# A change to a kernel

A Trainium2 kernel in raw Bass. Each change is traced through the code before it is run; then its result is given, and at the end why.

## The inputs

From the reference program:

~~~python
kernel_name = 'mk_adaln_ffn_d1_seqx_r8_5de5d0'
~~~

The reference program's inputs, by name, type and shape:

~~~text
x: float32 [32, 32, 256]
cond_2048: float32 [32, 256]
L0_cond_ada_w: float32 [256, 1536]
L0_cond_ada_b: float32 [1536]
L0_cond_qkv_w: float32 [256, 6144]
L0_cond_qkv_b: float32 [6144]
L0_cond_out_w: float32 [2048, 256]
L0_cond_out_b: float32 [256]
L0_cond_ffn_w1: float32 [256, 1024]
L0_cond_ffn_b1: float32 [1024]
L0_cond_ffn_w2: float32 [1024, 256]
L0_cond_ffn_b2: float32 [256]
L0_ffn_w1: float32 [1024, 256]
L0_ffn_g1: float32 [256]
L0_ffn_w2: float32 [1024, 256]
L0_ffn_g2: float32 [256]
L0_ffn_w3: float32 [256, 1024]
L0_ffn_g3: float32 [1024]
~~~

## The kernel

This version passes the check below. Parts that the changes do not touch are left out, as marked.

~~~python
from contextlib import ExitStack
import concourse.bass as bass
from concourse import mybir
F32 = mybir.dt.float32
F32R = mybir.dt.float32r
BF16 = mybir.dt.bfloat16
F16 = mybir.dt.float16
FP8 = mybir.dt.float8e4
ALU = mybir.AluOpType
ACT = mybir.ActivationFunctionType
AX = mybir.AxisListType
P = 128
# ... lines 13 to 46 left out
def adaln_bitffn(nc, x, cond, ada_w, ada_b, qkv_w, qkv_b, out_w, out_b, ffn_w1, ffn_b1, ffn_w2, ffn_b2,
                 w1, g1, w2, g2, w3, g3, out):
    NB, TB, D = x.shape
# ... lines 50 to 58 left out
    MLP = ffn_w1.shape[1]
# ... lines 60 to 63 left out
    NQ = T // QT
# ... lines 65 to 73 left out
    TERN_UNITS = (3, 5, 6)
# ... lines 75 to 91 left out
    with ExitStack() as ctx:
# ... lines 93 to 127 left out
        xa = sb("xa", [P, 2, D])
# ... lines 129 to 193 left out
        hqt_bf = [(qt_bf[:, b].rearrange("p s j t -> p (s j) t"), hqt_odd[:, b]) for b in range(NQ)]
# ... lines 195 to 198 left out
        late_xa = at("late_xa", [P, 2, D], F32, floor.where["w_hi0"] + 8 * MLP)
# ... lines 200 to 203 left out
        late_gb = at("late_gb", [P, 2, D], F32, floor.where["w_lo0"] + 8 * MLP)[:, :, :]
# ... lines 205 to 212 left out
        ada_bias = xa[:, 0, :]
# ... lines 214 to 216 left out
        proj_banks, att_banks, wide_banks = [ctx.enter_context(nc.psum_tensor(name, [P, 2, 512], F32))
                                             for name in ("proj_banks", "att_banks", "wide_banks")]
        proj_bank, att_bank, wide_bank = [[pair[:, i, :] for i in range(2)] for pair in (proj_banks, att_banks, wide_banks)]
# ... lines 220 to 229 left out
        row_rec = att_bank[1][:, 512 - 2 * HG:512]
        side = wide_bank[1]
        END_Z = [(b, t, c) for b in (NQ - 2, NQ - 1) for t in range(2) for c in range(2)]
        end_z_banks = [(proj_bank, att_bank, wide_bank)[i % 3] for i in range(len(END_Z))]
        end_ffn1_bank = (att_bank[1], att_bank[0])
        end_half_bank = ((out_bank, wide_bank[0]), proj_bank)
        end_turn_bank = wide_bank[1]
        end_last_bank = (att_bank, (wide_bank[1], turn_bank))
        end_rows = [bank[:, 0:D] for bank in (out_bank, turn_bank)]
        end_sum = (end_rows[0], late_xa[:, 1, :])
# ... lines 240 to 330 left out
        bias_made = sem("bias_made")
# ... lines 332 to 360 left out
        last_mm = sem("last_mm")
# ... lines 362 to 365 left out
        mid_scaled = sem("mid_scaled")
# ... lines 367 to 506 left out
        def _(pe):
# ... lines 508 to 520 left out
            def qk_unit(u, h, late=None):
# ... lines 522 to 531 left out
                elif u > 0 and h == 0:
                    pe.wait_ge(shifted, u)
                elif u > 0:
                    pe.wait_ge(v_kept, 2 * u)
                for s in range(2):
                    cols = [slice(c * CH + (s * KD + k) * HW + r * P, c * CH + (s * KD + k) * HW + (r + 1) * P)
# ... lines 538 to 555 left out
            def first_qk_unit(u):
                Q = quarter(u)
                pe.wait_ge(x1_hi_made, Q + 1)
                qk_unit(u, 0, ("rhs", (x1_lo_made, Q + 1)))
            def v_unit(u, t):
# ... lines 561 to 564 left out
                tok = slice(t * P, (t + 1) * P)
                cols = [slice(SLOT + k * GC, SLOT + (k + 1) * GC) for k in range(KD)]
# ... lines 567 to 569 left out
            def score(u):
                pe.wait_ge(qk_kept, 2 * HG * (u + 1))
                pe.wait_ge(v_kept, 2 * u + 1)
                for t in range(2):
                    for h in range(HG):
                        cols = slice((t * HG + h) * TB, (t * HG + h + 1) * TB)
                        for j in range(BPT):
                            tok = slice(t * P + j * TB, t * P + (j + 1) * TB)
# ... lines 578 to 580 left out
            def attend(u):
# ... lines 582 to 588 left out
                elif u in TERN_UNITS:
                    pe.wait_ge(tern_kept, 2 * TERN_UNITS.index(u) + 2)
                elif u == NU - 1:
                    pe.wait_ge(shifted, NU)
                    pe.wait_ge(v_kept, 2 * NU)
                elif u > HALF:
# ... lines 595 to 597 left out
                    elif u % 2 == 1 and u > HALF + 1:
# ... lines 599 to 601 left out
                for t in range(2):
                    for h in range(HG):
                        for j in range(BPT):
                            r = slice(j * TB, (j + 1) * TB)
# ... lines 606 to 609 left out
            def out_proj(u, t):
                g, Q, j = group(u), quarter(u), u % 2
                if t == 0:
# ... lines 613 to 616 left out
                    elif j == 0 and u > HALF:
# ... lines 618 to 649 left out
            def x_turn(Q):
                pe.wait_ge(xn_ready, 2 * (Q + 1))
                if Q > 0:
                    pe.wait_ge(x1_lo_made, Q)
                    pe.wait_ge(x1_scaled, 1)
                if Q == NQ - 1:
                    pe.wait_ge(abs_read, 1)
                for k in range(KD):
                    for j in range(2):
                        mm = pe.transpose(turn_bank[:, k * QT + j * P:k * QT + (j + 1) * P],
                                          xn[:, j, k * P:(k + 1) * P], ident[:, :])
                mm.then_inc(x_turned, 1)
# ... lines 662 to 669 left out
            def tern_turn(p):
                pe.wait_ge(tern_ready, p + 1)
                if p == 0:
                    pe.wait_ge(ident_h_made, 1)
                else:
                    pe.wait_ge(tern_kept, 2 * p)
                pe.wait_ge(at_lo_made, 2 * TERN_UNITS[p])
                for b in range(2):
                    dst = wide_bank[b][:, :].bitcast(F16)
                    for m in range(MT):
                        c0 = b * MLP + m * P if TERN_ORDER[p] == 2 else m * D + b * P
                        mm = pe.transpose(dst[:, m * P:(m + 1) * P], tern[p % 2][:, c0:c0 + P], ident_h[:, :])
                    mm.then_inc(tern_turned, 1)
# ... lines 683 to 691 left out
            def end_x2_turn(b, t):
                pe.wait_ge(xn2_ready, 2 * b + t + 1)
                pe.wait_ge(at_lo_made, 2 * NU)
                for k in range(KD):
                    mm = pe.transpose(att_bank[t][:, k * P:(k + 1) * P], xn2[:, t, k * P:(k + 1) * P], ident[:, :])
                mm.then_inc(x2_turned, 1)
            def ffn1(b, tiles, banks=wide_bank, end=False):
                if tiles[0] == 0:
# ... lines 700 to 703 left out
                    elif b >= 1:
                        pe.wait_ge(h_ready, 4 * b)
                for m in tiles:
# ... lines 707 to 709 left out
                    cols = slice(m * P, (m + 1) * P)
# ... lines 711 to 716 left out
            def ffn2(b, t):
# ... lines 718 to 722 left out
                tok = slice(t * P, (t + 1) * P)
# ... lines 724 to 730 left out
            def late_ffn2(b, t, j):
# ... lines 732 to 735 left out
                tok = slice(t * P, (t + 1) * P)
# ... lines 737 to 743 left out
            def end_ffn2(b, j, t):
# ... lines 745 to 747 left out
                elif j == 0:
# ... lines 749 to 751 left out
                tok = slice(t * P, (t + 1) * P)
# ... lines 753 to 757 left out
            def q_turn(b, t, bank=turn_bank, xg=xg, alone=False, free=False):
# ... lines 759 to 768 left out
                elif t == 1 and not alone:
# ... lines 770 to 788 left out
            def end_z(i):
# ... lines 790 to 792 left out
                if not earlier:
                    if end_z_banks[i] is wide_bank:
                        pe.wait_ge(gelu_done, MT * (NQ - 1))
                    elif end_z_banks[i] is att_bank:
# ... lines 797 to 800 left out
            def hq_turn(b, t, rows, bank=turn_bank):
# ... lines 802 to 805 left out
                elif bank is turn_bank:
# ... lines 807 to 813 left out
            def last_product(b, t, dst, cols, rows):
                pe.wait_ge(hq_kept, 2 * b + t + 1)
                for m in range(MT):
                    mm = pe.matmul(dst[:, cols], rows[:, m, :], w3t[:, m, :], start=(m == 0), stop=(m == MT - 1))
                mm.then_inc(last_mm, 1)
            def last_of_pair(a, b, t):
                pe.wait_ge(gelu_done, MT * b + 6)
                last_product(a, t, wide_bank[0], slice(t * D, (t + 1) * D), hqt_bf[a][t])
            def keep_running(n, bank=att_bank[1], of=ident[:, :]):
                for i in range(n):
                    pe.matmul(bank[:, 0:P], of, of, start=True, stop=True)
            def keep_wide(n):
                pe.matmul(att_bank[1][:, 0:n * P].rearrange("p (r c) -> p r c", r=n), filler,
                          filler.unsqueeze(1).broadcast_to([P, n, P]), start=True, stop=True)
            pe.wait_ge(filler_made, 1)
            keep_wide(4)
            keep_wide(1)
            pe.wait_ge(ident_made, 2)
            pe.wait_ge(cond_in, 16)
            for k in range(KD):
                mm = pe.transpose(proj_bank[0][:, k * NB:(k + 1) * NB], cond_rows[:, k * P:(k + 1) * P], ident[0:NB, 0:NB])
            mm.then_inc(turned0, 1)
            keep_wide(2)
            pe.wait_ge(cols_made, 1)
            ada_cols(proj_bank[1], 0, ada1_in, (KD, KD + 1), ADA_COPIES)
            pe.wait_ge(bias_in, 48)
            pe.transpose(att_bank[0][:, 0:NBIAS], bias_rows, ident[0:NBIAS, 0:NBIAS]).then_inc(turned0, 1)
            x_turn(0)
            ada_cols(out_bank, 0, ada1_in, range(KD), ADA_COPIES)
            keep_wide(1)
            keep_wide(4)
            opening_qk()
            for u in range(HALF):
                if u > 0 and u % 2 == 0:
                    first_qk_unit(u)
                elif u > 1:
                    qk_unit(u, 0)
                if u > 0:
# ... lines 852 to 860 stand in the diff
                qk_unit(u, 2)
                if u > 1:
                    attend(u - 1)
                qk_unit(u, HG - 1)
                v_unit(u, 0)
                v_unit(u, 1)
                if u in (2, 4, 5):
                    tern_total((2, 4, 5).index(u))
# ... lines 869 to 881 stand in the diff
                    qk_unit(u, 0)
                qk_unit(u, 1)
                attend(u - 1)
                qk_unit(u, 2)
                qk_unit(u, 3)
                v_unit(u, 0)
                v_unit(u, 1)
                score(u)
                if a >= 0:
                    q_turn(a, 0)
                out_proj(u - 1, 0)
                if a >= 0:
                    pe.wait_ge(at_lo_made, 2 * u)
                    z_product(a, 0, 0)
                out_proj(u - 1, 1)
                if a >= 0:
                    q_turn(a, 1)
                    z_product(a, 0, 1)
                u = u + 1
                qk_unit(u, 0)
                if a >= 0:
                    z_product(a, 1, 0)
                qk_unit(u, 1)
                if a >= 0:
                    z_product(a, 1, 1)
                qk_unit(u, 2)
                qk_unit(u, 3)
                if b >= 0:
                    x2_turn(b)
                attend(u - 1)
                v_unit(u, 0)
# ... lines 913 to 915 left out
                if u < NU - 1:
# ... lines 917 to 926 left out
                    if a >= 0:
                        last_of_pair(a, b, 0)
                        hq_turn(a, 1, h_tiles[1], att_bank[0])
# ... lines 930 to 938 left out
            out_proj(NU - 2, 1)
            pe.wait_ge(at_lo_made, 2 * (NU - 1))
            ffn1(a, range(0, 3))
            attend(NU - 1)
            ffn1(a, range(3, 6))
            for t in range(2):
                out_proj(NU - 1, t)
            hq_turn(a - 1, 0, h_tiles[0])
            ffn1(a, range(6, MT))
            for t in range(2):
                for j in range(2):
                    late_ffn2(a, t, j)
            for t in range(2):
                end_x2_turn(b, t)
            for j in (2, 3):
                for t in range(2):
                    late_ffn2(a, t, j)
            hq_turn(a - 1, 1, h_tiles[1])
            ffn1(b, range(MT), end_ffn1_bank, True)
            for t in range(2):
                end_ffn2(b, 0, t)
            q_turn(a, 0, wide_bank[0], late_xg, free=True)
            for t in range(2):
                end_ffn2(b, 1, t)
            q_turn(a, 1, wide_bank[1], late_xg, free=True)
            end_z(0)
            end_z(1)
            for t in range(2):
                for j in (2, 3):
                    end_ffn2(b, j, t)
            end_z(2)
            end_z(3)
            pe.wait_ge(h_ready, 4 * a + 2)
            for t in range(2):
                last_product(a - 1, t, att_bank[0], slice(t * D, (t + 1) * D), hqt_bf[a - 1][t])
            pe.wait_ge(end_added, 2)
            keep_running(5)
            q_turn(b, 0, out_bank)
            q_turn(b, 1, turn_bank, alone=True)
            pe.wait_ge(mid_scaled, 2)
            end_z(4)
            end_z(5)
            end_z(6)
            end_z(7)
            for n in (2, 3, 4):
                keep_running(4, turn_bank)
                pe.wait_ge(h_ready, 4 * b + n)
            half_cols = (hqt_bf[b][0], late_hqt[1])
            def end_last(t):
                pe.wait_ge(h_ready, 4 * b + 4)
                last_product(a, t, end_last_bank[0][t], slice(0, D), (late_hqt[0], hqt_bf[a][0])[t])
            def end_hq_turn(t, bank):
                pe.wait_ge(late_rounded, t + 1)
                pe.wait_ge(h_ready, 4 * b + 2)
                for m in range(MT):
                    mm = pe.transpose(bank[:, :].bitcast(F16)[:, m * P:(m + 1) * P],
                                      rounded(late_hw[t][:, m * P:(m + 1) * P]), ident_h[:, :])
                mm.then_inc(hq_turned, 1)
            def half_turn(t, i):
                pe.wait_ge(hq_rounded, 2 * (NQ - 2) + 2 * t + i + 1)
                pe.wait_ge(q_kept, 2 * NQ)
                pe.wait_ge(h_ready, 4 * b + 4)
                for m in range(MT // 2):
                    c0 = (i * MT // 2 + m) * P
                    mm = pe.transpose(end_half_bank[t][i][:, 0:D].bitcast(F16)[:, m * P:(m + 1) * P],
                                      rounded(late_weighted[:, t, c0:c0 + P]), ident_h[:, :])
                mm.then_inc(half_turned, 1)
            def half_product(t, i):
                if t == 1 and i == 1:
                    pe.wait_ge(half_kept_dve, 1)
                else:
                    pe.wait_ge(half_kept, 2 * t + i + 1)
                if i == 0:
                    pe.wait_ge(hq_kept, 2 * b)
                for m in range(i * MT // 2, (i + 1) * MT // 2):
                    mm = pe.matmul(end_last_bank[1][t][:, 0:D], half_cols[t][:, m, :], w3t[:, m, :],
                                   start=(m == 0), stop=(m == MT - 1))
                if i == 1:
                    mm.then_inc(last_mm, 1)
# ... lines 1018 to 1027 stand in the diff
                half_product(0, i)
            for i in range(2):
                half_product(1, i)
        @block.vector
        def _(dve):
            own = Count(startup_steps)
            steps = Count(ffn_steps)
            def after(n):
                dve.wait_ge(startup_steps, n)
            def ffn_after(n):
                dve.wait_ge(ffn_steps, n)
            dve.memset(filler, 1.0).then_inc(filler_made, 1)
            dve.wait_ge(ident_made, 2)
            dve.tensor_copy(ident_h[:, :], ident[:, :]).then_inc(ident_h_made, 1)
            def x_stats(i):
                dve.wait_ge(x_in[i], 16)
                for t in (2 * i, 2 * i + 1):
                    n = own.up(dve.bn_stats(bn[:, t, :], xin[:, t, :]))
                for t in (2 * i, 2 * i + 1):
                    after(n)
                    dve.bn_aggr(mv[:, t, :], bn[:, t, :]).then_inc(var_ready, 1)
                dve.wait_ge(var_ready, 2 * i + 2)
                dve.tensor_scalar(var_eps[:, 2 * i:2 * i + 2], mv[:, 2 * i:2 * i + 2, 1], LN_EPS, None,
                                  ALU.add).then_inc(eps_added, 1)
            def x_norm(Q):
                dve.wait_ge(rstd_ready, Q + 1)
                if Q > 0:
                    dve.wait_ge(x_turned, Q)
                for t in range(2):
                    i = 2 * Q + t
                    dve.tensor_scalar(xn[:, t, :], xin[:, i, :], mv[:, i, 0:1], rstd[:, i:i + 1], ALU.subtract,
                                      ALU.mult).then_inc(xn_ready, 1)
# ... lines 1060 to 1075 left out
            def ada_part(i, n, src, scale, copies=1):
                cols = slice(KD, 2 * KD) if scale else slice(0, KD)
# ... lines 1078 to 1095 left out
            def low_qk(c):
                s = slice(c * CH, (c + 1) * CH)
# ... lines 1098 to 1114 left out
            def split_qk(g, c):
                s = slice(c * CH, (c + 1) * CH)
                dve.wait_ge(qkw_in[c], 32 * (g + 1))
                if g >= 2:
                    dve.wait_ge(projected, NPROJ * (g + 4) + 2 * (c + 1))
                dve.tensor_copy(w_hi[g % 2][:, s], stage[:, s]).then_inc(qk_hi, 1)
# ... lines 1121 to 1151 left out
            def keep_v(u, t):
                dve.wait_ge(projected, NPROJ * u + HG + t + 1)
                dve.wait_ge(bv_in[u % 2], 16 * (1 + u // HALF))
                if u > 0:
                    dve.wait_ge(attended, 2 * u - 1 + t)
                else:
                    dve.wait_ge(cols_made, 2)
                dve.tensor_tensor(v_sb[:, t, :], proj_bank[t][:, :], bv_row[:, u % 2, :], ALU.add).then_inc(v_kept, 1)
# ... lines 1160 to 1166 left out
                dve.tensor_tensor(scores[:, :, :], src, row_max[:, :].unsqueeze(2).broadcast_to([P, 2 * HG, TB]),
                                  ALU.subtract).then_inc(shifted, 1)
            def softmax_sum(u):
                dve.wait_ge(exp_done, u + 1)
                dve.tensor_reduce(row_sum[:, :], scores[:, :, :], AX.X, ALU.add).then_inc(sum_ready, 1)
                dve.wait_ge(sum_ready, u + 1)
                dve.reciprocal(row_rec, row_sum[:, :]).then_inc(rec_ready, 1)
            def softmax_scale(u):
                sc = scores[:, :, :]
                dve.wait_ge(rec_ready, u + 1)
                dve.tensor_tensor(sc, sc, row_rec.unsqueeze(2).broadcast_to([P, 2 * HG, TB]),
                                  ALU.mult).then_inc(normed, 1)
                dve.wait_ge(normed, u + 1)
                dve.transpose(probs_t[:, :, :], sc).then_inc(probs_turned, 1)
            def softmax_norm(u):
                softmax_sum(u)
                softmax_scale(u)
            def at_turn(u, p):
                dve.wait_ge(attended, 2 * u + 2)
                dve.transpose(att_from(u, p), attended_rows(u, p)).then_inc(at_turned, 1)
            def at_low(u, p):
                dve.wait_ge(at_hi_made, 2 * u + p + 1)
                dve.tensor_tensor(att_to(at_lo, p), att_from(u, p), att_to(at_hi, p).bitcast(F32),
                                  ALU.subtract).then_inc(at_lo_made, 1)
            def attention_tail(u):
                if u > 0:
                    for p in range(2):
                        at_turn(u - 1, p)
                    keep_v(u, 0)
                    for p in range(2):
                        at_low(u - 1, p)
# ... lines 1198 to 1204 stand in the diff
                    dve.wait_ge(acc_done, NQ)
                    if b > 0:
# ... lines 1207 to 1212 stand in the diff
                dve.wait_ge(res_done, b + 1)
                stats = [steps.up(dve.bn_stats(bn2[:, t, :], xa[:, t, :])) for t in range(2)]
                for t in range(2):
                    ffn_after(stats[t])
                    dve.bn_aggr(mv2[:, t, :], bn2[:, t, :]).then_inc(var2_ready, 1)
            def x2_norm(b, xa=xa):
                dve.wait_ge(rstd2_ready, b + 1)
                for t in range(2):
                    dve.tensor_scalar(xn2[:, t, :], xa[:, t, :], mv2[:, t, 0:1], rstd2[:, t:t + 1], ALU.subtract,
                                      ALU.mult).then_inc(xn2_ready, 1)
            def x2_scale(b):
                dve.wait_ge(x2_turned, b + 1)
                d4 = x2.rearrange("p k (b t) -> p k b t", b=QB)
                s4 = turn_bank[:, :].rearrange("p (k b t) -> p k b t", k=KD, b=QB)
                dve.tensor_tensor(d4, s4, conditions(3 * KD, b), ALU.mult).then_inc(x2_scaled, 1)
                dve.wait_ge(x2_scaled, b + 1)
                dve.tensor_tensor(d4, d4, conditions(2 * KD, b), ALU.add).then_inc(x2_ready, 1)
            def x2_low(b, n, src=x2, tok=slice(0, QT)):
                dve.wait_ge(x2_hi_made, n)
                dve.tensor_tensor(x1_lo[:, b, :, tok], src[:, :, tok], x1_hi[:, b, :, tok].bitcast(F32),
                                  ALU.subtract).then_inc(x2_lo_made, 1)
            def end_x2_scale(b):
                d4 = [late_x2[:, :, t * P:(t + 1) * P].rearrange("p k (b t) -> p k b t", b=BPT) for t in range(2)]
                for t in range(2):
                    dve.wait_ge(x2_turned, b + t + 1)
                    s4 = att_bank[t][:, 0:KD * P].rearrange("p (k b t) -> p k b t", k=KD, b=BPT)
                    dve.tensor_tensor(d4[t], s4, conditions(3 * KD, b, BPT, t * BPT), ALU.mult).then_inc(x2_scaled, 1)
                for t in range(2):
                    dve.wait_ge(x2_scaled, b + t + 1)
                    dve.tensor_tensor(d4[t], d4[t], conditions(2 * KD, b, BPT, t * BPT), ALU.add).then_inc(x2_ready, 1)
                for t in range(2):
                    dve.wait_ge(x2_ready, b + t + 1)
                    tok = slice(t * P, (t + 1) * P)
                    dve.tensor_copy(x1_hi[:, b, :, tok], late_x2[:, :, tok]).then_inc(x2_hi_made, 1)
                for t in range(2):
                    x2_low(b, b + t + 1, late_x2, slice(t * P, (t + 1) * P))
            def ffn_residual(b, bank=turn_bank, xa=xa, gate=gate2):
# ... lines 1250 to 1254 left out
                dve.tensor_tensor(xa[:, :, :], xa[:, :, :], gb, ALU.add).then_inc(xc_ready, 1)
            def quantise_weigh(b, t, xa=xa, xg=xg):
                dve.wait_ge(xc_ready, b + 1)
                return steps.up(dve.tensor_tensor(xg[:, t], xa[:, t, :].unsqueeze(1).broadcast_to([P, 2, D]),
# ... lines 1259 to 1277 left out
            def end_quantise(b, xa, xg, first):
                dve.wait_ge(xc_ready, b + 1)
                dve.tensor_tensor(xg, xa[:, :, :].unsqueeze(2).broadcast_to([P, 2, 2, D]),
# ... lines 1281 to 1308 left out
            def last_add(b, t):
                dve.wait_ge(bias_made, b + 1)
                dve.wait_ge(end_gated, t + 1)
                dve.tensor_tensor(end_sum[t], end_rows[t], late_xa[:, t, :], ALU.add).then_inc(end_added, 1)
# ... lines 1313 to 1334 left out
            def last_product(b):
                dve.wait_ge(rms_ready, 2 * b + 2)
                return steps.up(dve.tensor_tensor(qmax[:, :, :], amax[:, :, :],
                                                  rms[:, :].unsqueeze(2).broadcast_to([P, 2, 2]), ALU.mult))
# ... lines 1339 to 1358 left out
            def hidden(b, t, c, banks=wide_bank, h=h_tiles):
                cols = slice(c * MC, (c + 1) * MC)
                dve.wait_ge(deq_made, 2 * b + t + 1)
                dve.wait_ge(silu_done, 4 * b + 2 * t + c + 1)
                dve.scalar_tensor_tensor(h[t][:, cols], banks[1][:, :], deq[:, b % 2, t, 1:2], swish[:, cols],
                                         ALU.mult, ALU.mult).then_inc(h_ready, 1)
# ... lines 1365 to 1378 left out
                dve.tensor_scalar(hdeq[:, b % 2, t:t + 1], hqmax[:, b % 2, t:t + 1], 0.5 / 127.0 / QUANT_CAP, alpha[:, 2:3], ALU.mult,
                                  ALU.mult).then_inc(hdeq_made, 1)
            def hidden_round(b, t, maximum):
                ffn_after(steps.up(hidden_scales(b, t, maximum)))
                dve.tensor_scalar(h_tiles[t], h_tiles[t], hqscale[:, b % 2, t:t + 1], ROUND, ALU.mult, ALU.add).then_inc(hq_rounded, 1)
            def output(b, t, src):
                tile = xin[:, 2 * b + t, :]
                dve.wait_ge(x_again[b], 16)
                dve.wait_ge(hdeq_made, 2 * b + t + 1)
                dve.scalar_tensor_tensor(tile, src, hdeq[:, b % 2, t:t + 1], tile, ALU.mult, ALU.add).then_inc(out_ready, 1)
            def outputs(b, bank=wide_bank[0]):
                dve.wait_ge(last_mm, 2 * b + 2)
                for t in range(2):
                    output(b, t, bank[:, t * D:(t + 1) * D])
            x_stats(0)
            x_norm(0)
            dve.wait_ge(cols_made, 2)
            opening_x()
            for u in range(HALF):
                if u == 0:
                    x_stats(1)
                    x_norm(1)
                    for t in range(2):
                        keep_v(0, t)
                    softmax_shift(0)
                else:
                    softmax_norm(u - 1)
                if u == 1:
                    x1_make(1)
                elif u in (2, 4):
                    if u == 2:
# ... lines 1410 to 1415 stand in the diff
                elif u == 6:
                    tern_make(2, n)
                elif u == 7:
                    tern_ratio()
                    split_v(2)
                    split_qk(3, 0)
# ... lines 1422 to 1440 stand in the diff
                u, b, a = HALF + 2 * q, q - 1, q - 2
                if a >= 0:
                    ffn_residual(a)
                    dve.wait_ge(g_scaled, 2)
                    weighed = [quantise_weigh(a, t) for t in range(2)]
                for p in range(2):
                    at_turn(u - 1, p)
                if a >= 0:
                    ffn_after(weighed[0])
                    quantise_round(a, 0, quantise_amax(0))
                    ffn_after(weighed[1])
                if a == 0:
                    keep_v(u, 0)
                    for p in range(2):
                        at_low(u - 1, p)
                    softmax_shift(u)
                    quantise_deq(a, 0)
                    quantise_round(a, 1, quantise_amax(1))
                elif a == 1:
                    maxima = quantise_amax(1)
                    at_low(u - 1, 0)
                    keep_v(u, 0)
                    at_low(u - 1, 1)
                    quantise_round(a, 1, maxima)
                    softmax_shift(u)
                    quantise_deq(a, 0)
                else:
                    if q == 0:
                        split_v(3)
                    keep_v(u, 0)
                    for p in range(2):
# ... lines 1472 to 1487 stand in the diff
                    hidden(a, 1, 0)
                u = u + 1
                if b >= 0:
                    x2_norm(b)
                if a < 0:
                    softmax_sum(u - 1)
                softmax_scale(u - 1)
                if a >= 0:
                    hidden(a, 1, 1)
                if b >= 0:
                    x2_scale(b)
                for p in range(2):
                    at_turn(u - 1, p)
                keep_v(u, 0)
                for p in range(2):
# ... lines 1503 to 1510 stand in the diff
                        hidden_round(a, 0, hidden_max(a, 0, h_tiles[0]))
                        hidden_deq(a, 0)
                    softmax_norm(u)
                    if a >= 0:
                        dve.wait_ge(g_weighed, 2 * a + 2)
                        hidden_round(a, 1, hidden_max(a, 1, h_tiles[1]))
                        hidden_deq(a, 1)
                        outputs(a)
                else:
                    softmax_norm(u)
                    dve.wait_ge(g_weighed, 2 * a + 1)
                    maximum = hidden_max(a, 0, h_tiles[0])
                    for p in range(2):
                        at_turn(u, p)
                    for p in range(2):
                        at_low(u, p)
                    hidden_round(a, 0, maximum)
                    dve.wait_ge(g_weighed, 2 * a + 2)
                    maximum = hidden_max(a, 1, h_tiles[1])
            a, b = NQ - 2, NQ - 1
            def h_low(b, j):
# ... lines 1532 to 1538 stand in the diff
            h_low(a, 2)
            h_low(a, 3)
            end_x2_scale(b)
            hidden_deq(a - 1, 0)
            ffn_residual(a, proj_bank[0])
            def between():
                hidden_deq(a - 1, 1)
                h_low(b, 0)
            end_quantise(a, xa, late_xg[:, :, :, :], between)
            for j in range(1, MT // 2):
                h_low(b, j)
            half = [slice(i * MC, (i + 1) * MC) for i in range(2)]
            def scale_last(t, inverse):
                dve.wait_ge(hrms_ready, 2 * b + t + 1)
                ffn_after(inverse)
                dve.tensor_scalar(hqscale[:, b % 2, t:t + 1], hqrec[:, b % 2, t:t + 1], 127.0, hrms[:, b % 2, t:t + 1],
                                  ALU.mult, ALU.min).then_inc(hq_scaled, 1)
            def round_last(t):
                dve.wait_ge(hq_scaled, 2 + t + 1)
                for i in range(2):
                    dve.tensor_scalar(late_weighted[:, t, half[i]], late_weighted[:, t, half[i]], hqscale[:, b % 2, t:t + 1],
                                      ROUND, ALU.mult, ALU.add).then_inc(hq_rounded, 1)
            end_hidden(0, late_h)
            end_hidden(1, late_h)
            for t in range(2):
                last_gate(b, t)
                last_add(b, t)
                last_weigh(t)
            maxima = last_amax()
            inverse = last_inverse(maxima)
            last_scale(b, inverse)
            last_round(b)
            product = last_product(b)
# ... lines 1572 to 1606 left out
            for i, src in enumerate((*end_last_bank[0], *end_last_bank[1])):
                dve.wait_ge(last_mm, 2 * a + i + 1)
                output(a + i // 2, i % 2, src[:, 0:D])
        @block.scalar
        def _(act):
# ... lines 1612 to 1615 left out
            def load_table(function):
                act.activation(table_dump[:, :], ident[:, 0:1], function).then_inc(table_loaded, 1)
# ... lines 1618 to 1629 left out
            def acc_keep(Q):
# ... lines 1631 to 1634 left out
                act.copy(xa[:, :, :], out_bank[:, :].rearrange("p (i d) -> p i d", i=2)).then_inc(acc_kept, 1)
            def high_qk(g, c):
                s = slice(c * CH, (c + 1) * CH)
# ... lines 1638 to 1667 left out
            def high_f2():
                act.wait_ge(f2_in, 16)
                act.wait_ge(tern_turned, 4)
                for j in range(2):
                    m = slice(j * MT // 2, (j + 1) * MT // 2)
# ... lines 1673 to 1676 left out
            def gelu(b, pair, banks=wide_bank):
# ... lines 1678 to 1686 left out
                for m in (2 * pair, 2 * pair + 1):
                    act.activation(hf(m)[:, 0, :], banks[pair % 2][:, (m % 2) * QT:(m % 2 + 1) * QT], ACT.Gelu,
# ... lines 1689 to 1694 left out
            def square(b, t, xa=xa, others=None):
# ... lines 1696 to 1700 left out
                act.activation(dump[:, 0:D], xa[:, t, :], ACT.Square, accum_out=sq_sum[:, t:t + 1]).then_inc(sq_ready, 1)
# ... lines 1702 to 1709 left out
            def scale_rows():
                act.wait_ge(rows_in, 16 * 4)
                act.activation(g12_row[:, :, :], g12_row[:, :, :], ACT.Copy, scale=QUANT_CAP).then_inc(g_scaled, 1)
                act.wait_ge(g3_in, 16)
                act.activation(g3_row[:, :], g3_row[:, :], ACT.Copy, scale=QUANT_CAP).then_inc(g_scaled, 1)
            def keep_q(b, t, bank=turn_bank):
                act.wait_ge(q_turned, 2 * b + t + 1)
                act.activation(qt_bf[:, b, t, :, :], bank[:, t * D:(t + 1) * D].bitcast(F16).rearrange(
                    "p (j t) -> p j t", j=2 * KD), ACT.Copy, bias=-ROWS).then_inc(q_kept, 1)
# ... lines 1719 to 1743 left out
            def keep_hq(b, t, dst, bank=turn_bank):
                act.wait_ge(hq_turned, 2 * b + t + 1)
                act.activation(dst, bank[:, :].bitcast(F16).rearrange("p (m t) -> p m t", m=MT), ACT.Copy,
                               bias=-ROWS).then_inc(hq_kept, 1)
            act.wait_ge(ident_made, 2)
            load_table(ACT.Exp)
# ... lines 1750 to 1752 left out
            act.copy(bias_cols[:, :], att_bank[0][:, 0:NBIAS]).then_inc(cols_made, 1)
# ... lines 1754 to 1758 left out
            for u in range(HALF):
                if u in (1, 4, 6):
                    exponent(u - 1)
                for h in ((1, 0, 2, 3) if u == 1 else range(HG)):
                    if u - 1 in TERN_UNITS and h < 2:
                        tern_keep(TERN_UNITS.index(u - 1), h)
# ... lines 1765 to 1769 left out
                    elif u == 2 and h == 1:
# ... lines 1771 to 1780 left out
                elif u == 2:
                    tern_abs(1)
                elif u == 3:
                    tern_abs(2)
                elif u == 4:
                    high_f1()
                elif u == 7:
# ... lines 1788 to 1790 left out
                    act.activation(alpha_q[:, :], alpha[:, :], ACT.Copy, scale=0.5 / 127.0 / QUANT_CAP).then_inc(ln_done, 1)
                    load_table(ACT.Exp)
# ... lines 1793 to 1796 left out
            for q in range(NQ):
                u, b, a = HALF + 2 * q, q - 1, q - 2
                if a >= 0:
                    load_table(ACT.Exp)
                for h in range(HG):
# ... lines 1802 to 1805 left out
                    elif h >= 2:
# ... lines 1807 to 1810 left out
                    keep_q(a, 0)
                exponent(u)
                if a >= 0:
                    load_table(ACT.Silu)
                    silu(a, 0, 0)
                    keep_q(a, 1)
                    silu(a, 0, 1)
                if q == 0:
                    acc_keep(NQ - 1)
                u = u + 1
                keep_qk(u, 0)
                if a >= 0:
                    silu(a, 1, 0)
                keep_qk(u, 1)
                if a >= 0:
                    silu(a, 1, 1)
                keep_qk(u, 2)
                if a >= 0:
                    load_table(ACT.Exp)
                keep_qk(u, 3)
                if a >= 0:
                    square_hidden(a, 0)
                if q == 0:
                    high_wo(3)
                if b >= 0:
                    x2_high(b)
                for p in range(2):
                    at_high(u - 1, p)
                if a >= 0:
                    square_hidden(a, 1)
                exponent(u)
                if b < 0:
# ... lines 1843 to 1849 stand in the diff
                        for p in range(2):
                            at_high(u, p)
                    gelu(b, 1)
                    h_high(b, 1)
                    if 0 <= a and u < NU - 1:
                        keep_hq(a, 0, hqt_bf[a][0])
                    gelu(b, 2)
                    h_high(b, 2)
                    if u == NU - 1:
                        keep_hq(a, 0, hqt_bf[a][0])
                    gelu(b, 3)
                    h_high(b, 3)
                    if 0 <= a and u < NU - 1:
                        keep_hq(a, 1, hqt_bf[a][1], att_bank[0])
            a, b = NQ - 2, NQ - 1
            keep_hq(a - 1, 1, hqt_bf[a - 1][1])
            gelu(b, 0, end_ffn1_bank)
            for t in range(2):
                square(a, t)
            gelu(b, 1, end_ffn1_bank)
            h_high(b, 0)
            gelu(b, 2, end_ffn1_bank)
            h_high(b, 1)
            gelu(b, 3, end_ffn1_bank)
            load_table(ACT.Silu)
            keep_q(a, 0, wide_bank[0])
            h_high(b, 2)
            h_high(b, 3)
            def late_round(t):
                act.wait_ge(hq_scaled, t + 1)
                act.activation(late_hw[t], late_hw[t], ACT.Identity, scale=hqscale[:, a % 2, t:t + 1],
                               bias=round_col[:, :]).then_inc(late_rounded, 1)
            def keep_half(t, i):
                act.wait_ge(half_turned, 2 * t + i + 1)
                act.activation((hqt_bf[b][0], late_hqt[1])[t][:, i * MT // 2:(i + 1) * MT // 2, :],
                               end_half_bank[t][i][:, 0:D].bitcast(F16).rearrange("p (m t) -> p m t", m=MT // 2), ACT.Copy,
                               bias=-ROWS).then_inc(half_kept, 1)
            def round_tile():
                act.wait_ge(q_scaled, 2)
                for i in range(2):
                    act.activation(xg[:, 1, i, :], xg[:, 1, i, :], ACT.Identity, scale=qscale[:, 1, i:i + 1],
                                   bias=round_col[:, :]).then_inc(q_rounded_act, 1)
            end_silu(0)
            end_silu(1)
            keep_q(a, 1, wide_bank[1])
            square_hidden(a, 0, late_h, 6)
            end_square(b, 0, 5)
            end_silu(2)
# ... lines 1898 to 1904 stand in the diff
                               scale=hdeq[:, (a - 1) % 2, t:t + 1]).then_inc(mid_scaled, 1)
            round_tile()
            keep_q(b, 0, out_bank)
            keep_q(b, 1, turn_bank)
            end_silu(4)
            end_silu(5)
            end_silu(6)
            square_hidden(a, 1, late_h, 8)
            end_silu(7)
            square_hidden(b, 0, None, 8)
            late_round(0)
            square_hidden(b, 1, None, 8)
            late_round(1)
            keep_hq(a, 0, late_hqt[0][:, :, :])
            keep_hq(a, 1, hqt_bf[a][0], end_turn_bank)
            keep_half(0, 0)
            keep_half(0, 1)
            keep_half(1, 0)
        @block.gpsimd
        def _(pool):
            pool.memset(ident[:, :], 0.0).then_inc(ident_made, 1)
            pool.wait_ge(ident_made, 1)
            pool.affine_select(out=ident[:, :], in_=ident[:, :], compare_op=ALU.not_equal, fill=1.0, base=0,
                               pattern=[[-1, P]], channel_multiplier=1).then_inc(ident_made, 1)
            pool.memset(minus_half[:, :], -0.5).then_inc(const_made, 1)
            pool.memset(round_col[:, :], ROUND).then_inc(const_made, 1)
            pool.memset(ones[:, :], 1.0).then_inc(const_made, 1)
            pool.wait_ge(const_made, 3)
            def inv_sqrt(dst, src, made):
                pool.tensor_tensor(dst, src, minus_half[:, 0:src.shape[1]], ALU.pow).then_inc(made, 1)
            def x_rstd(i):
                pool.wait_ge(eps_added, i + 1)
                inv_sqrt(rstd[:, 2 * i:2 * i + 2], var_eps[:, 2 * i:2 * i + 2], rstd_ready)
            def low_half(g, c):
                s = slice(c * CH, (c + 1) * CH)
# ... lines 1940 to 1955 left out
            def low_f2():
                for j in range(2):
                    m = slice(j * MT // 2, (j + 1) * MT // 2)
# ... lines 1959 to 1961 left out
            def accumulate(Q):
# ... lines 1963 to 1966 left out
                pool.tensor_tensor(xa[:, :, :], xa[:, :, :], rows, ALU.add).then_inc(acc_biased, 1)
                pool.wait_ge(acc_biased, Q + 1)
                pool.tensor_tensor(xa[:, :, :], xa[:, :, :], gate1[:, :, :], ALU.mult).then_inc(gate1_read, 1)
                pool.wait_ge(gate1_read, Q + 1)
                tiles = xin[:, 2 * Q:2 * Q + 2, :]
                pool.tensor_tensor(tiles, tiles, xa[:, :, :], ALU.add).then_inc(acc_done, 1)
# ... lines 1973 to 1983 left out
            def ffn_bias(b, xa=xa, gb=gb):
                pool.wait_ge(gb_made, b + 1)
                pool.wait_ge(xn2_ready, 2 * b + 2)
                pool.tensor_tensor(xa[:, :, :], xa[:, :, :], gb, ALU.add).then_inc(bias_made, 1)
            def h_low(b, j):
                m = slice(2 * j, 2 * j + 2)
# ... lines 1990 to 2057 left out
            def end_weigh(i, dst, h):
                q, t, c = END_Z[i]
                cols = slice(c * MC, (c + 1) * MC)
# ... lines 2061 to 2064 left out
            gate_bias(b, gate1, late_gb)
            rms_of_both(a)
            pool.wait_ge(h_lo_dve, 6)
            ffn_bias(b, late_xa, late_gb)
# ... lines 2069 to 2077 left out
            pool.wait_ge(mid_scaled, 2)
            pool.tensor_tensor(xin[:, 2 * (a - 1):2 * a, :], xin[:, 2 * (a - 1):2 * a, :], late_gb, ALU.add).then_inc(mid_ready, 1)
# ... lines 2080 to 2104 left out
~~~

## The check

Each version is built for the chip and then run in the instruction-level simulator with its race detector on. The run must end, and the outputs must be finite and agree with the reference within bounds. A version can fail by a data race, a semaphore race, a deadlock, NaN or inf, wrong values, a read of memory that it has not written, or a refusal by the build. The simulator fills memory that was never written with NaN and refuses most reads of bytes that still belong to an earlier tile.

## Change 1, to the kernel above

~~~diff
--- before.py
+++ after.py
@@ -852,9 +852,8 @@
                     qk_unit(u, 1)
                 if u == 1:
                     qk_unit(u, 0)
-                if u in (2, 4):
-                    x_turn(u // 2 + 1)
                 if u == 2:
+                    x_turn(2)
                     rows_turn()
                 if u == 1:
                     attend(0)
@@ -869,13 +868,15 @@
                 score(u)
                 if u == 0:
                     x_turn(1)
-                else:
+                elif u == 3:
+                    x_turn(3)
+                if u in TERN_UNITS:
+                    tern_turn(TERN_UNITS.index(u))
+                if u > 0:
                     for t in range(2):
                         out_proj(u - 1, t)
                 if u == 1:
                     condition_rows()
-                if u in TERN_UNITS:
-                    tern_turn(TERN_UNITS.index(u))
             for q in range(NQ):
                 u, b, a = HALF + 2 * q, q - 1, q - 2
                 if q != 2:
@@ -1018,10 +1019,10 @@
             end_hq_turn(0, turn_bank)
             keep_running(4)
             end_hq_turn(1, end_turn_bank)
-            end_last(0)
-            half_turn(0, 0)
-            half_turn(0, 1)
-            end_last(1)
+            for i in range(2):
+                half_turn(0, i)
+            for t in range(2):
+                end_last(t)
             for i in range(2):
                 half_turn(1, i)
             for i in range(2):
@@ -1198,7 +1199,7 @@
                     if u == 6:
                         split_qk(2, 0)
                     keep_v(u, 1)
-            def residual(b, xa=xa):
+            def residual_gate(b, xa=xa):
                 dve.wait_ge(gate1_in, 16 * BPT * (NQ + b + 1))
                 dve.wait_ge(out_mm, 2 * (HALF + 2 * b + 2))
                 if xa is not late_xa:
@@ -1207,6 +1208,7 @@
                         dve.wait_ge(sq_ready, 2 * b)
                 o3 = out_bank[:, :].rearrange("p (i d) -> p i d", i=2)
                 dve.tensor_tensor(xa[:, :, :], o3, gate1[:, :, :], ALU.mult).then_inc(out_read, 1)
+            def residual_add(b, xa=xa):
                 dve.wait_ge(out_read, b + 1)
                 dve.tensor_tensor(xa[:, :, :], xa[:, :, :], xin[:, 2 * b:2 * b + 2, :], ALU.add).then_inc(res_done, 1)
             def residual_stats(b, xa=xa):
@@ -1410,6 +1412,7 @@
                         late_conditions()
                     x1_make(u // 2 + 1)
                 elif u == 3:
+                    x_norm(3)
                     tern_make(0, tern_thresholds(0))
                 elif u == 5:
                     tern_make(1, tern_thresholds(1))
@@ -1422,19 +1425,17 @@
                 attention_tail(u)
                 if u == 5:
                     n = tern_thresholds(2)
-                elif u == 6:
-                    split_qk(2, 1)
                 elif u == 7:
                     split_qk(3, 1)
                 if u > 0:
                     softmax_shift(u)
+                if u == 6:
+                    split_qk(2, 1)
                 if u == 1:
                     for i in range(2, NQ):
                         x_stats(i)
                     x_norm(2)
                     condition_bias()
-                elif u == 3:
-                    x_norm(3)
             dve.wait_ge(rows_in, 16 * 4)
             softmax_norm(HALF - 1)
             for q in range(NQ):
@@ -1472,16 +1473,16 @@
                         at_low(u - 1, p)
                 if a >= 0:
                     quantise_deq(a, 1)
+                    hidden(a, 0, 0)
                 keep_v(u, 1)
-                if a >= 0:
-                    hidden(a, 0, 0)
-                else:
+                if a < 0:
                     softmax_shift(u)
                 if b >= 0:
-                    residual(b)
+                    residual_gate(b)
                 if a >= 0:
                     hidden(a, 0, 1)
                 if b >= 0:
+                    residual_add(b)
                     residual_stats(b)
                 if a >= 0:
                     softmax_sum(u)
@@ -1503,8 +1504,11 @@
                     at_low(u - 1, p)
                 if b >= 0:
                     x2_low(b, b + 1)
-                keep_v(u, 1)
+                if a < 0:
+                    keep_v(u, 1)
                 softmax_shift(u)
+                if a >= 0:
+                    keep_v(u, 1)
                 if u < NU - 1:
                     if a >= 0:
                         dve.wait_ge(g_weighed, 2 * a + 1)
@@ -1532,7 +1536,8 @@
                 m = slice(2 * j, 2 * j + 2)
                 dve.wait_ge(h_hi_made, (MT // 2) * b + j + 1)
                 dve.tensor_tensor(h_lo[:, m, :], hf(2 * j, 2), h_hi[:, m, :].bitcast(F32), ALU.subtract).then_inc(h_lo_dve, 1)
-            residual(b, late_xa)
+            residual_gate(b, late_xa)
+            residual_add(b, late_xa)
             residual_stats(b, late_xa)
             hidden_round(a - 1, 1, maximum)
             x2_norm(b, late_xa)
@@ -1843,7 +1848,8 @@
                     high_f2()
                     scale_rows()
                 else:
-                    load_table(ACT.Gelu)
+                    if a < 0:
+                        load_table(ACT.Gelu)
                     gelu(b, 0)
                     h_high(b, 0)
                     if u == NU - 1:
@@ -1898,7 +1904,7 @@
             end_square(b, 1, 5)
             end_silu(3)
             for t in range(2):
-                act.wait_ge(last_mm, 2 * a)
+                act.wait_ge(last_mm, 2 * (a - 1) + t + 1)
                 act.wait_ge(hdeq_made, 2 * (a - 1) + t + 1)
                 act.wait_ge(bias_made, NQ)
                 act.activation(late_gb[:, t, :], att_bank[0][:, t * D:(t + 1) * D], ACT.Copy,
~~~

### Trace

1. Hunks in order.
 - PE loop: `x_turn(3)` moves from unit 4 to unit 3 after `score(3)`; `tern_turn` (wide_bank) goes ahead of `out_proj`.
 - PE end: `half_turn(0, i)` (out_bank, wide_bank[0]) goes ahead of `end_last(0)` (att_bank[0]).
 - DVE: `residual` becomes `residual_gate` and `residual_add` (xa, out_read, res_done).
 - DVE: `x_norm(3)` (xn) goes ahead of `tern_make(0)`; `split_qk(2, 1)` goes after `softmax_shift(6)`.
 - DVE second half: `hidden(a, 0, 0)` goes ahead of `keep_v(u, 1)`; `hidden(a, 0, 1)` sits between gate and add; for odd u with a >= 0, `keep_v(u, 1)` follows `softmax_shift(u)`.
 - DVE end: the split residual is called on late_xa.
 - ACT: the Gelu `load_table` runs only for a < 0.
 - ACT end: the wait `last_mm >= 2*a` becomes `2*(a-1)+t+1`, ahead of reads of att_bank[0].

2. `x_norm(3)` earlier: is xn free? It waits `rstd_ready` 4 and `x_turned` 3. The third turn is `x_turn(2)`, on PE in unit 2, whose own wait `xn_ready` 6 is met by `x_norm(2)` in DVE unit 1. DVE unit 3 can therefore proceed, and the reads of xn are complete. Whether the hidden body of `tern_make` uses xn as scratch is not printed.

3. `x_turn(3)` at unit 3 waits `xn_ready` 8, `x1_lo_made` 3, `x1_scaled` 1 and `abs_read` 1. `x1_lo_made` 3 comes from `x1_make(2)` in DVE unit 2. `tern_thresholds(0)`, the likely source of `abs_read`, sits early in DVE unit 3, ahead of the tail. In the printed loop no other PE call between the new and old place targets turn_bank: `tern_turn(0)` uses wide_bank. `tern_total(1)` still comes later, in unit 4.

4. `tern_turn` before `out_proj`: can it wait on something `out_proj(u-1)` must free? For u = 3 it waits `tern_ready` 1 and `at_lo_made` 6; for u = 5, `tern_ready` 2, `tern_kept` 2, `at_lo_made` 10; for u = 6, `tern_ready` 3, `tern_kept` 4, `at_lo_made` 12. Each `tern_make` precedes `attention_tail(u)`, which makes the at_lo that `out_proj(u-1)` itself consumes, so it could never have depended on that projection. The keeps counted come one unit after the earlier turn. No cycle arises.

5. End turns: `half_turn(0, i)` waits `hq_rounded` 5 and 6, `q_kept` 8, `h_ready` 16. Those cover `keep_q(b, 0, out_bank)` and the hidden reads of `end_z(5)` in wide_bank. `end_last(0)` then `end_last(1)` still give `last_mm` 5 and 6 in order. The printed DVE waits on these counts stand in the final output loop, after `round_last`. Lines 1572 to 1606 are not printed, but no printed line needs count 5 earlier.

6. Residual split: `residual_add` keeps `dve.wait_ge(out_read, b + 1)`, so the in-place update of xa is ordered despite the `hidden` between. That `hidden` touches h and wide_bank. It needs `silu(a, 0, 1)`, whose PE product follows `out_proj(u-1, 1)` and `q_turn(a, 1)`; the printed ACT order before it holds `exponent(u)` and `keep_q(a, 1)`, not a use of `res_done`.

7. `hidden(a, 0, 0)` before `keep_v(u, 1)`: for q = 2, u = 12, a = 0, it waits `silu_done` 1. `exponent(12)` needs `shifted` 13, issued earlier in the a == 0 branch. `score(12)` waits `v_kept` 25, given by `keep_v(12, 0)`. Count 26 is first asked for by `qk_unit(13, 1)`, after `z_product(0, 0, 0)` and `(0, 0, 1)`. q = 3 has the same order with u = 14. This stays live as far as printed; the bodies of `q_turn` and `z_product` are partly hidden.

8. `keep_v(u, 1)` after the shift at u = 13 and 15: `score` needs 2u+1 only. The next `qk_unit(14, 1)` waits `v_kept` 28, and `attend(15)` waits `v_kept` 32. Those waits protect proj_bank[1] and v_sb.

9. `split_qk(2, 1)` waits `projected` through the second chunk of unit 6, reached before `score(6)`. Group 2 weights are first used in the second half. Being later in DVE order only delays `qk_hi`; no printed step of score 6 needs it.

10. The Gelu table: does ACT compute Gelu with the Exp set active? The dummy `load_table` only forces an early switch. The Trainium skill's ScalarE: Activation LUTs page says the compiler back end places a load before every activation that needs one. Values stay right; no printed wait on `table_loaded` counts the dropped increments.

11. The mid scaling: with a = 2, the old wait was `last_mm >= 4` for both trips. The new one is 3 for t = 0 and 4 for t = 1. PE runs
 `last_product(a - 1, t, att_bank[0], slice(t * D, (t + 1) * D), hqt_bf[a - 1][t])`
 for t = 0, raising the count from 2 to 3, and for t = 1, raising it to 4. Both write att_bank[0]: `proj_banks`, `att_banks` and `wide_banks` are `[P, 2, 512]` F32, so `att_bank[0]` is one 2 KiB bank, columns 0:D and D:2D across all 128 partitions.

12. At count 3, ACT may start `act.activation(late_gb[:, 0, :], att_bank[0][:, 0:D], ...)` while PE issues the eight matmuls of t = 1 into the same bank. Does another wait order them? `hdeq_made` 3 comes from DVE `hidden_deq(1, 0)`, before `end_quantise`. `bias_made` 4 comes from pool after `xn2_ready` 8 and `h_lo_dve` 6, both DVE work. `end_silu(3)` follows `end_z(3)`, which PE issues before these products. None carries the completion of the t = 1 group. In reverse, PE waits for `mid_scaled` 2 only before `end_z(4)`, after both groups.

13. Are disjoint columns enough? The Trainium skill's PSUM page says a TensorE write and a ScalarE read of one bank and quadrant at once collide even on disjoint columns, and asks for guarding by bank and quadrant. The t = 0 values themselves survive the second `start=True`, which clears bits and not data, so the hazard is access ordering rather than overwritten data.

14. Timing could hide the overlap if ACT arrives after both groups, because `end_square(b, 1, 5)` and `end_silu(3)` stand before it. No semaphore guarantees that. Elsewhere, in `outputs`, the code waits for a full pair (`2 * b + 2`) before reading a shared bank.

15. Weighing: the reorders of steps 2 to 9 keep their waits and counts, and the table change is harmless. The one wait that was weakened leaves an ACT read of att_bank[0] unordered with PE writes to that bank. The forecast is a data race of the PSUM bank kind. The doubt is whether the detector reports it if the schedule happens to separate the accesses.

Verdict before the run: it fails with a data race (chance of passing: 29 in 100).

### Result

The version failed with a data race.

~~~text
PsumBankConflict: PSUM bank conflict (core 0): Activation READ(att_banks) and the earlier PE WRITE(att_banks) both use PSUM bank 2, partitions 0-31, and nothing orders them: the earlier instruction is PE instruction #2989 and engine Activation is only synchronized with PE instructions through #2981.
Prior Instruction I-3867 :  PE Matmult out=[dt.float32@att_banks_set+256:[[1024, 128], [1, 256]]] in=[dt.float8e4@w3t_88_set+1792:[[2048, 128], [1, 256]], dt.bfloat16@hqt_odd_127_set+1920:[[4096, 128], [1, 128]]] start_tensor_calc=False stop_tensor_calc=True tile_size=(128, 128) tile_position=(0, 0)  update:S[last_mm]++1
Current Instruction I-5654 : ACT Activation wait:S[bias_made]>=4 out=[dt.float32@late_gb_140_set:[[512, 128], [1, 256]]] in=[dt.float32@att_banks_set:[[1024, 128], [1, 256]], 0, dt.float32@hdeq_121_set+2:[[4, 128], [1, 1]], 0] func=ActivationFunctionType.Copy  update:S[mid_scaled]++1
~~~

## Trying a fix

Steps 11 to 13 found it. PE #2989 is the last t = 1 matmul (`att_banks` +256); the t = 0 `Activation` reads offset 0 of bank 2, knowing PE only through #2981, eight matmuls earlier. Its `last_mm` wait must again count both products: `2 * a`, 4.

~~~diff
--- before.py
+++ after.py
@@ -1905,5 +1905,5 @@
             end_silu(3)
             for t in range(2):
-                act.wait_ge(last_mm, 2 * (a - 1) + t + 1)
+                act.wait_ge(last_mm, 2 * a)
                 act.wait_ge(hdeq_made, 2 * (a - 1) + t + 1)
                 act.wait_ge(bias_made, NQ)
~~~

Count 4 of `last_mm` arrives with the final t = 1 matmul, so both ACT reads of `att_bank[0]` follow every write of the pair. No cycle arises: PE issues both products before its wait for `mid_scaled` 2. The other final products keep a bank each, so their single counts suffice. What remains is a second fault in the reordered parts, perhaps in a left-out body, that the first message hid. Chance of passing: 88 in 100.

The patched version passed the check.

The run confirms that restoring count 4 orders both reads of `att_bank[0]` after both products; the patched version was not run on a chip. The patch cures the fault by undoing one line, and gives up the overlap of the t = 0 scaling with the t = 1 product. "must again count both products" is too strong: PE could instead wait for `mid_scaled` 1 between the products, untested here. The other hunks passed together, and none was proven alone.

## Why change 1 failed

The deciding rule is the Trainium skill's PSUM page: a TensorE write and another engine's read are kept apart by bank and quadrant, whatever the columns. Before the change, one count that covered the whole pair protected both reads. A chip would be exposed too: status 1004 and wrong read data if the accesses overlap (not run).

The trace in hindsight. Steps 11 and 12 decided it, and step 13 supplied the rule. The result settles the doubt of steps 14 and 15: the checker judges ordering, so ACT arriving late would not have hidden the fault. The patched version keeps the reorders of steps 2 to 9 and the table change of step 10, so the check accepts them together. Steps 2, 3, 5, 7 and 9 leaned partly on unprinted bodies, such as the likely source of `abs_read` in step 3.

To carry over. When a wait for a pair of matmul groups is relaxed to one count per group, check whether both groups write the same PSUM bank and quadrant. Disjoint columns do not make an early read by another engine safe.
